# A change to a kernel

A Trainium2 kernel in raw Bass. Each change is traced through the code before it is run; then its result is given, and at the end why.

## The inputs

From the reference program:

~~~python
kernel_name = 'mk_gnn_ffn_d1_gnn_r8_5dc0b3'
~~~

The reference program's inputs, by name, type and shape:

~~~text
x: float32 [6250, 512]
src: int32 [106250]
dst: int32 [106250]
L0_gnn_Wh: float32 [4, 512, 128]
L0_gnn_att_src: float32 [4, 128]
L0_gnn_att_dst: float32 [4, 128]
L0_gnn_bias_h: float32 [4, 128]
L0_gnn_W_out: float32 [512, 512]
L0_gnn_b_out: float32 [512]
L0_gnn_gamma: float32 [512]
L0_gnn_beta: float32 [512]
L0_ffn_Wr_sp: float32 [512, 8]
L0_ffn_br_sp: float32 [8]
L0_ffn_Wr_fq: float32 [512, 8]
L0_ffn_br_fq: float32 [8]
L0_ffn_Ws1: float32 [512, 256]
L0_ffn_bs1: float32 [256]
L0_ffn_Ws2: float32 [256, 512]
L0_ffn_bs2: float32 [512]
L0_ffn_W1_sp: float32 [8, 512, 256]
L0_ffn_b1_sp: float32 [8, 256]
L0_ffn_W2_sp: float32 [8, 256, 512]
L0_ffn_b2_sp: float32 [8, 512]
L0_ffn_W1_fq: float32 [8, 512, 256]
L0_ffn_b1_fq: float32 [8, 256]
L0_ffn_W2_fq: float32 [8, 256, 512]
L0_ffn_b2_fq: float32 [8, 512]
~~~

## The kernel

This version passes the check below. Parts that the changes do not touch are left out, as marked.

~~~python
from contextlib import ExitStack
import concourse.bass as bass
from concourse import mybir
F32 = mybir.dt.float32
BF16 = mybir.dt.bfloat16
I32 = mybir.dt.int32
ALU = mybir.AluOpType
ACT = mybir.ActivationFunctionType
AX_X = mybir.AxisListType.X
P = 128
N = 6250
D = 512
KD = D // P
# ... lines 14 to 16 left out
NT = (N + P - 1) // P
NP = NT * P
LAST = N - (NT - 1) * P
GE = 256
NG = (E + GE - 1) // GE
PAD = NG * GE - E
U = NG + NT - 1
CP = 116
NC = U // CP
TU = 2 * U
SLOPE = 0.2
EPS = 1e-5
BIG = 1.0e30
FF = 256
# ... lines 31 to 37 stand in the diff
        ctx.enter_context(nc.allow_non_contiguous_dma(reason="small columns and index rows"))
        def dram(name, shape, dt=F32):
            if scratch == "Internal":
                return nc.dram_tensor(name, shape, dt).ap()
            return nc.dram_tensor("dbg_" + name, shape, dt, kind=scratch).ap()
        held = []
        def sem(name):
            held.append(nc.alloc_semaphore(name))
            return held[-1]
        def phase(run, *args):
            run(*args)
            nc.clear_and_free_semaphores(list(held))
            held.clear()
            nc.all_engine_barrier()
        def sems(name, n):
            return [sem(f"{name}{i}") for i in range(n)]
        def reused(eng, semaphore, value, n):
            if not isinstance(n, int) or n:
                eng.wait_ge(semaphore, value)
        def pipeline(eng, slots, total, stages, loops=()):
            rounds = total // slots
            def step(n, s, more=()):
                for lag, fn in (*stages, *more):
                    if s >= lag:
                        fn(n, s - lag)
                    elif not isinstance(n, int) or n:
                        fn(n - 1, s - lag + slots)
            for n in range(2):
                for s in range(slots):
                    step(n, s)
            first = 2
            for cut, more, at_cut in loops:
                with eng.Fori(first, cut) as i:
                    for s in range(slots):
                        step(i, s, more)
                at_cut()
                first = cut
            if first < rounds:
                with eng.Fori(first, rounds) as i:
                    for s in range(slots):
                        step(i, s)
            for t in range(rounds * slots, total + max(lag for lag, _ in stages)):
                for lag, fn in stages:
                    if t - lag < total:
                        fn((t - lag) // slots, (t - lag) % slots)
        def earlier(eng, semaphores, n, s, back, each=1):
            if s >= back:
                eng.wait_ge(semaphores[s - back], (n + 1) * each)
            elif not isinstance(n, int) or n:
                eng.wait_ge(semaphores[s - back + len(semaphores)], n * each)
        def sb(stack, name, shape, dt=F32):
            return stack.enter_context(nc.sbuf_tensor(name, shape, dt))
# ... lines 90 to 93 left out
        src_d = dram("src_d", [NG, GE], I32)
        dst_d = dram("dst_d", [NG, GE], I32)
        tile_d = dram("tile_d", [U], I32)
# ... lines 97 to 102 left out
        lg = sb(ctx, "lg", [P, NT, 2 * NE])
# ... lines 104 to 106 left out
        srcE = sb(edges, "srcE", [P, TU], I32)
        dlE = sb(edges, "dlE", [P, TU])
        trow = sb(edges, "trow", [1, U + 8], I32)
        hiE = sb(edges, "hiE", [P, TU])
        trow0 = sb(edges, "trow0", [1, U], I32)
        x9E = sb(edges, "x9E", [P, TU, 9])
        def constants():
            cz, ci = sem("cz"), sem("ci")
# ... lines 115 to 123 left out
        def project_nodes():
            S = 4
            with ExitStack() as c:
# ... lines 127 to 139 left out
                w_in, att_in, x_zero, passed = sem("w_in"), sem("att_in"), sem("x_zero"), sem("passedA")
                prod_ready, logits_ready = sems("prod_ready", S), sems("node_logits_ready", S)
                x_in, st_ready, mv_ready, ve_ready = sems("x_in", S), sems("st_ready", S), sems("mv_ready", S), sems("ve_ready", S)
                rstd_ready, xl_ready, xlT_ready, xT_ready = sems("rstd_ready", S), sems("xl_ready", S), sems("xlT_ready", S), sems("xT_ready", S)
                proj_ready, xp_ready, stored = sems("proj_ready", S), sems("xp_ready", S), sems("stored", S)
                def is_last(n, j):
                    return isinstance(n, int) and n * S + j == NT - 1
                with nc.Block() as block:
                    @block.sync
                    def _(sp):
                        def weights(n, j):
                            if isinstance(n, int) and n * S + j == 0:
# ... lines 152 to 155 left out
                        def load(n, j):
                            if is_last(n, j):
                                sp.wait_ge(x_zero, 1)
                                sp.dma_start(xin[0:LAST, j], a["x"][(NT - 1) * P:N, :]).then_inc(x_in[j], 16)
                            else:
                                reused(sp, xl_ready[j], n, n)
                                sp.dma_start(xin[:, j], a["x"][bass.ts(n * S + j, P), :]).then_inc(x_in[j], 16)
                        pipeline(sp, S, NT, [(0, load), (0, weights)])
                    @block.vector
                    def _(dve):
                        def stats(n, j):
                            if is_last(n, j):
# ... lines 168 to 176 left out
                        def normalise(n, j):
                            dve.wait_ge(rstd_ready[j], n + 1)
                            reused(dve, xlT_ready[j], n, n)
                            nc.vector.tensor_scalar(xl[:, j], xin[:, j], mv[:, j, 0:1], rstd[:, j, 0:1],
                                                    ALU.subtract, ALU.mult).then_inc(xl_ready[j], 1)
                        def copy_out(n, j):
                            dve.wait_ge(proj_ready[j], n + 1)
                            reused(dve, stored[j], n * 32, n)
                            reused(dve, prod_ready[j], n * 2, n)
                            nc.vector.tensor_copy(xp[:, j], psX[:, j % 2]).then_inc(xp_ready[j], 1)
                        def node_logits(n, j):
                            dve.wait_ge(prod_ready[j], n * 2 + 2)
                            nc.vector.tensor_reduce(aN[:, bass.ds(n * S + j, 1)].rearrange("p a e -> p (a e)"),
                                                    prod[:, j % 2].rearrange("p s h o -> p (s h) o"), AX_X, ALU.add).then_inc(logits_ready[j], 1)
                        pipeline(dve, S, NT, [(0, stats), (1, normalise), (3, copy_out), (4, node_logits)])
                    @block.gpsimd
                    def _(pool):
# ... lines 194 to 196 left out
                        def multiply(n, j):
                            if isinstance(n, int) and n * S + j == 0:
# ... lines 199 to 201 left out
                            for s in range(2):
                                nc.gpsimd.tensor_tensor(prod[:, j % 2, s].rearrange("p h o -> p (h o)"), xp[:, j],
                                                        att[:, s].rearrange("p h o -> p (h o)"), ALU.mult).then_inc(prod_ready[j], 1)
                        pipeline(pool, S, NT, [(0, deviation), (3, multiply)])
                    @block.tensor
                    def _(pe):
# ... lines 208 to 213 left out
                        def project(n, j):
                            if isinstance(n, int) and n * S + j == 0:
# ... lines 216 to 224 left out
                    def _(act):
# ... lines 226 to 229 left out
                        def store(n, j):
                            row = bass.ts(n * S + j, P)
                            act.wait_ge(xp_ready[j], n + 1)
                            act.dma_start(xp_d[row, :], xp[:, j]).then_inc(stored[j], 16)
                            act.wait_ge(logits_ready[j], n + 1)
                            act.dma_start(as_d[row, :], aN[:, bass.ds(n * S + j, 1), 0:H].rearrange("p a e -> p (a e)")).then_inc(stored[j], 16)
                        pipeline(act, S, NT, [(0, copy_turned), (4, store)])
                        for j in range(S):
                            act.wait_ge(stored[j], ((NT - 1 - j) // S + 1) * 32)
        def plan_units():
            with ExitStack() as c:
# ... lines 241 to 254 left out
                pad_set, edges_in, hi_in, iotas = sem("pad_set"), sem("edges_in"), sem("hi_in"), sem("iotas")
                rows_b, rows_out, lo_steps = sem("rows_b"), sem("rows_outB"), sem("lo_steps")
# ... lines 257 to 259 left out
                b1, key_b, gidx, rows_in, rows_f, tile_out, tile_in = (
                    sem("b1"), sem("key_b"), sem("gidx"), sem("rows_in"), sem("rows_f"), sem("tile_out"), sem("tile_in"))
                with nc.Block() as block:
# ... lines 263 to 300 left out
                    def _(dve):
# ... lines 302 to 320 left out
                        nc.vector.tensor_scalar(tbase[:], tu[:], float(P), None, ALU.mult).then_inc(b1, 1)
# ... lines 322 to 338 left out
        def rows_to_edges(pairs, tag):
            with ExitStack() as c:
                pt = ps(c, "pt" + tag, [P, 2, D])
                turned, copied = sem("turned" + tag), sem("copied" + tag)
# ... lines 343 to 359 left out
        def gather_logits():
            S, CU = 2, 8
            CT, VT = 2 * CU, 10
            CHUNKS = U // CU
            W = NT * H
            with ExitStack() as c:
# ... lines 366 to 377 left out
                ix = sb(c, "ixC", [P, S, CT - VT], I32)
# ... lines 379 to 381 left out
                iotas, prep, table_ready = sem("iotasC"), sem("prepC"), sem("table_ready")
                rows_in, ix_in, onehots = sems("rows_inC", S), sems("ix_inC", S), sems("onehots", S)
                dst_rows_in, dst_onehots, column_ready = sems("dst_rows_in", S), sems("dst_onehots", S), sem("column_ready")
                picked, selected, dst_picked, dst_kept = sems("picked", VT // 2), sems("selected", VT // 2), sems("dst_picked", S), sems("dst_kept", S)
                sel_read, gathered, kept, passed = sem("sel_read"), sems("gathered", S), sems("kept", S), sem("passedC")
                with nc.Block() as block:
                    @block.sync
                    def _(sp):
                        def load(n, s):
# ... lines 391 to 396 left out
                            sp.dma_start(ix[:, s], srcE[:, bass.ds((n * S + s) * CT + VT, CT - VT)]).then_inc(ix_in[s], 16)
                        pipeline(sp, S, CHUNKS, [(0, load)])
                    @block.gpsimd
                    def _(pool):
                        nc.gpsimd.iota(pidx[:], [[0, 1]], base=0, channel_multiplier=1).then_inc(iotas, 1)
                        nc.gpsimd.iota(hidx[:], [[1, NT], [0, H]], base=0, channel_multiplier=0).then_inc(iotas, 1)
                        def gather(n, s):
                            pool.wait_ge(ix_in[s], n * 16 + 16)
# ... lines 405 to 473 left out
                    def _(act):
# ... lines 475 to 485 left out
                        def keep(n, s):
                            act.wait_ge(gathered[s], n * (16 * (CT - VT)) + 16 * (CT - VT))
                            nc.scalar.copy(aE[:, bass.ds((n * S + s) * CT + VT, CT - VT), 0:H], gs[:, s]).then_inc(kept[s], 1)
# ... lines 489 to 491 left out
        def edges_to_rows():
            with ExitStack() as c:
                pt = ps(c, "ptC", [CP, 2, NC, P])
                turned, copied = sem("turnedC"), sem("copiedC")
# ... lines 496 to 512 left out
        def edge_softmax():
            with ExitStack() as c:
# ... lines 515 to 524 left out
                d1, rows_out, rows_back, car_out, car_back = (sem("d1"), sem("rows_out"), sem("rows_back"),
                                                              sem("car_out"), sem("car_back"))
                small_ready, carry_ready, logits_ready, exp_ready = sem("small_ready"), sem("carry_ready"), sem("logits_ready"), sem("exp_ready")
                self_summed = sem("self_summed")
                asv, aself, adst = aR[:, 0:H], aR[:, H:2 * H], aR[:, 2 * H:3 * H]
                with nc.Block() as block:
# ... lines 531 to 535 left out
                    def _(dve):
# ... lines 537 to 592 left out
                        for h in range(H):
                            link(nc.vector.tensor_tensor(fwd[:, h], fwd[:, h], aself[:, h], ALU.max))
                            for part in (asv, aself):
                                nc.vector.tensor_tensor(part[:, h], part[:, h], fwd[:, h], ALU.subtract).then_inc(logits_ready, 1)
# ... lines 597 to 600 left out
                    def _(act):
                        for h in range(H):
                            act.wait_ge(logits_ready, 2 * h + 2)
                            for part in (asv, aself):
                                nc.scalar.activation(part[:, h], part[:, h], ACT.Exp).then_inc(exp_ready, 1)
# ... lines 606 to 627 left out
        def aggregate():
            S, LAG = 8, 3
            UT = 2
            with ExitStack() as c:
                ix = sb(c, "ix", [P, S, UT], I32)
# ... lines 633 to 640 left out
                acc_zero, node_iota, node_row, passed = sem("acc_zero"), sem("node_iota"), sem("node_row"), sem("passedE")
                ix_in, g_in = sems("ix_in", S), sems("g_in", S * UT)
                weights_in, onehot_ready = sems("weights_in", S), sems("onehot_ready", S)
                scaled_act, scaled_dve, summed, added = sems("scaled_act", S), sems("scaled_dve", S), sems("summed", S), sems("added", S)
                def tiles(n, s):
                    return bass.ds(n * (S * UT) + s * UT, UT)
                with nc.Block() as block:
                    @block.sync
                    def _(sp):
                        def indices(n, s):
                            for k in range(UT):
                                reused(sp, g_in[s * UT + k], n * 16, n)
                            sp.dma_start(ix[:, s], srcE[:, tiles(n, s)]).then_inc(ix_in[s], 16)
                        pipeline(sp, S, U, [(0, indices)])
                    @block.gpsimd
                    def _(pool):
                        nc.gpsimd.iota(nodei[:], [[1, P]], base=0, channel_multiplier=0).then_inc(node_iota, 1)
                        def gather(n, s):
                            pool.wait_ge(ix_in[s], n * 16 + 16)
# ... lines 660 to 667 left out
                    def _(dve):
# ... lines 669 to 674 left out
                        ZT = -(-(NT - 1) // (2 * S))
                        def zero(n, s):
                            if isinstance(n, int) and n < 2:
                                first = 1 + (n * S + s) * ZT
                                nc.vector.memset(acc[:, first:min(NT, first + ZT)], 0.0).then_inc(acc_zero, 1)
# ... lines 680 to 689 left out
                        def scale(n, s):
                            for k in range(UT):
                                dve.wait_ge(g_in[s * UT + k], n * 16 + 16)
                                for h in range(2, H):
                                    nc.vector.tensor_scalar(g[:, s, k, h], g[:, s, k, h], x9[:, s, k, h:h + 1], None,
                                                            ALU.mult).then_inc(scaled_dve[s], 1)
# ... lines 696 to 740 left out
        def finish_nodes():
            S = 6
            with ExitStack() as c:
# ... lines 744 to 769 left out
                w_in, wT_turned, wT_ready, sums_ready = sem("w_inF"), sem("wT_turned"), sem("wT_ready"), sem("sums_ready")
                x_in, x_zero, passed = sems("x_inF", S), sem("x_zeroF"), sem("passedF")
                self_added, hh_ready, hT_turned, hT_ready = sems("self_added", S), sems("hh_ready", S), sems("hT_turned", S), sems("hT_ready", S)
                y_summed, y_ready, st_ready, mv_ready = sems("y_summed", S), sems("y_readyF", S), sems("st_readyF", S), sems("mv_readyF", S)
                ve_ready, rstd_ready, norm_steps = sems("ve_readyF", S), sems("rstd_readyF", S), sems("norm_steps", S)
                b_summed, b_ready, b_split, b_in = sem("b_summed"), sem("b_ready"), sem("b_split"), sem("b_in")
                xb_ready, x1_ready, x1b_ready = sems("xb_ready", S), sems("x1_ready", S), sems("x1b_ready", S)
                xl_ready, xl_turned, x2T_ready = sems("xl_readyF", S), sems("xl_turned", S), sems("x2T_ready", S)
                lg_summed, lg_ready, x2T_stored = sems("lg_summed", S), sems("lg_ready", S), sems("x2T_stored", S)
                xl_stored, z_stored = sems("xl_stored", S), sems("z_stored", S)
                LOADS = 8
                def is_last(n, j):
                    return isinstance(n, int) and n * S + j == NT - 1
                with nc.Block() as block:
                    @block.sync
                    def _(sp):
                        sp.dma_start(wo, a["W_out"].rearrange("(k p) i -> p k i", p=P)).then_inc(w_in, 16)
                        for b, bank in enumerate(("sp", "fq")):
                            sp.dma_start(wr[:, :, b * NE:(b + 1) * NE], a["Wr_" + bank].rearrange("(k p) e -> p k e", p=P)).then_inc(w_in, 16)
# ... lines 789 to 793 left out
                        def load(n, j):
# ... lines 795 to 797 left out
                            if is_last(n, j):
                                sp.wait_ge(x_zero, 1)
                                sp.dma_start(xin[0:LAST, j], a["x"][(NT - 1) * P:N, :]).then_inc(x_in[j], 16)
# ... lines 801 to 804 left out
                        def store(n, j):
                            sp.wait_ge(xl_ready[j], n + 1)
                            sp.dma_start(xl_d[bass.ts(n * S + j, P), :], xl[:, j % 3]).then_inc(xl_stored[j], 16)
                            sp.wait_ge(x1b_ready[j], n + 1)
                            sp.dma_start(z_d[bass.ts(n * S + j, P), :], x1b[:, j % 3]).then_inc(z_stored[j], 16)
                        pipeline(sp, S, NT, [(0, load), (S - 1, store)])
                    @block.gpsimd
                    def _(pool):
# ... lines 813 to 820 left out
                        def deviation(which):
                            def fn(n, j):
# ... lines 823 to 826 left out
                                nc.gpsimd.tensor_tensor(rstd[:, j, which, 1:2], ve[:, j, which, 1:2], rstd[:, j, which, 0:1],
                                                        ALU.mult).then_inc(rstd_ready[j], 1)
# ... lines 829 to 835 left out
                    def _(dve):
# ... lines 837 to 841 left out
                        nc.vector.tensor_scalar(rsum[:], accs[:, :, 8:9].to_broadcast([P, NT, H]), -1.0, 1.0, ALU.mult, ALU.add).then_inc(sums_ready, 1)
# ... lines 843 to 877 left out
                        def residual(n, j):
                            dve.wait_ge(y_ready[j], n + 1)
                            nc.vector.tensor_tensor(y[:, j % 2], y[:, j % 2], row["gamma"][:], ALU.mult).then_inc(norm_steps[j], 1)
# ... lines 881 to 930 left out
                    def _(act):
# ... lines 932 to 937 left out
                        def scale_heads(n, j):
                            act.wait_ge(self_added[j], n * 4 + 4)
                            for h in range(H):
                                cols = slice(h * HD, (h + 1) * HD)
                                nc.scalar.activation(xp[:, j, cols], xp[:, j, cols], ACT.Copy, scale=rsum[:, bass.ds(n * S + j, 1), h]).then_inc(hh_ready[j], 1)
# ... lines 943 to 952 left out
                        def copy_rows(n, j):
# ... lines 954 to 958 left out
                            act.dma_start(x2T_d[bass.ts(n * S + j, P), :], x2T[:, j % 2]).then_inc(x2T_stored[j], 16)
                        def copy_logits(n, j):
                            act.wait_ge(lg_summed[j], n + 1)
                            nc.scalar.copy(lg[:, bass.ds(n * S + j, 1)].rearrange("p a e -> p (a e)"), psR[:, 0, 0:2 * NE]).then_inc(lg_ready[j], 1)
                        pipeline(act, S, NT, [(3, normalise_out), (5, copy_rows), (4, normalise_residual), (6, copy_logits),
                                               (0, scale_heads), (0, copy_heads)])
                        for j in range(S):
                            for stored in (xl_stored, z_stored, x2T_stored):
                                act.wait_ge(stored[j], 16 * ((NT - 1 - j) // S + 1))
        def route():
            B2 = 2 * NE
            with ExitStack() as c:
# ... lines 971 to 982 left out
                br_in = sem("br_in")
# ... lines 984 to 1004 left out
                free = rec[:, NE:].rearrange("p e c -> p (e c)")
                xT, z = free[:, 0:S * D].rearrange("p (s d) -> p s d", d=D), free[:, S * D:2 * S * D].rearrange("p (s d) -> p s d", d=D)
                free = free[:, 2 * S * D:]
                ws1, ws2 = free[:, 0:KD * FF].rearrange("p (k f) -> p k f", f=FF), free[:, KD * FF:KD * FF + FF // P * D].rearrange("p (k o) -> p k o", o=D)
                free = free[:, KD * FF + FF // P * D:]
                ys, free = free[:, 0:2 * D].rearrange("p (s d) -> p s d", d=D), free[:, 2 * D:]
# ... lines 1011 to 1013 left out
                ws_in, xT_in, z_in = sem("ws_in"), sems("xT_inG", S), sems("z_inG", S)
                up_summed, hs_ready, down_summed = sems("up_summedG", S), sems("hs_ready", S), sems("down_summedG", S)
                ys_ready, z_ready, z_stored = sems("ys_ready", S), sems("z_ready", S), sems("z_storedG", S)
                staged, scattered = sems("staged", S), sems("scattered", S)
                g1, gz, g2, g3, g4, filled = sem("g1"), sem("gz"), sem("g2"), sem("g3"), sem("g4"), sem("filled")
                e_ready, e_done, perm_in, passed = sem("e_ready"), sem("e_done"), sem("perm_in"), sem("passedG")
# ... lines 1020 to 1022 left out
                def total_on(eng, unit, first):
                    def fn(n, j):
                        if (isinstance(n, int) and n < 2) == first:
                            eng.wait_ge(z_in[j], n * 16 + 16)
# ... lines 1027 to 1029 left out
                with nc.Block() as block:
                    @block.gpsimd
                    def _(pool):
                        nc.gpsimd.iota(iota8[:], [[0, 2], [1, NE]], base=0, channel_multiplier=0).then_inc(gz, 1)
                        nc.gpsimd.iota(prow[:], [[0, 1]], base=0, channel_multiplier=1).then_inc(gz, 1)
                        nc.gpsimd.iota(toki[:], [[P, NT]], base=0, channel_multiplier=1).then_inc(gz, 1)
                        nc.gpsimd.iota(jrow[:], [[1, ET]], base=0, channel_multiplier=0).then_inc(gz, 1)
# ... lines 1037 to 1043 left out
                        def scatter(n, j):
                            pool.wait_ge(staged[j], n * 2 + 2)
                            pool.sem_inc(passed, 1)
                            for b in range(2):
                                pool.indirect_dma_start(perm_d, bass.IndirectOffsetOnAxis(ap=idx[:, j, b:b + 1], axis=0),
                                                        tok[:, j:j + 1], None, bounds_check=2 * ET * P - 1,
                                                        oob_is_err=False).then_inc(scattered[j], 16)
                        pipeline(pool, S, NT, [(0, total_on(pool, nc.gpsimd, True)), (4, scatter)])
                    @block.sync
                    def _(sp):
                        for b, bank in enumerate(("sp", "fq")):
                            sp.dma_start(br[:, b * NE:(b + 1) * NE], a["br_" + bank].partition_broadcast(P)).then_inc(br_in, 16)
# ... lines 1056 to 1060 left out
                        def load(n, j):
                            tile = bass.ts(n * S + j, P)
                            reused(sp, up_summed[j], n, n)
                            sp.dma_start(xT[:, j], x2T_d[tile, :]).then_inc(xT_in[j], 16)
                            reused(sp, z_stored[j], n * 16, n)
                            sp.dma_start(z[:, j], z_d[tile, :]).then_inc(z_in[j], 16)
                        def load_expert(n, j):
                            if j == S - 1:
                                load_weights(sp, "sp", NE - 1 - n if isinstance(n, int) else n - 2)
                        pipeline(sp, S, NT, [(0, load), (0, load_expert)])
# ... lines 1071 to 1075 left out
                    def _(act):
                        act.wait_ge(ws_in, 48)
                        def exp(n, j):
                            if isinstance(n, int) and n * S + j == 1:
                                act.wait_ge(e_ready, 1)
                                nc.scalar.activation(ex[:], ex[:], ACT.Exp).then_inc(e_done, 1)
                        def gelu(n, j):
# ... lines 1083 to 1091 left out
                        def store(n, j):
                            act.wait_ge(z_ready[j], n + 1)
                            act.dma_start(z_d[bass.ts(n * S + j, P), :], z[:, j]).then_inc(z_stored[j], 16)
                        pipeline(act, S, NT, [(0, gelu), (1, copy_down), (0, exp), (3, store)])
# ... lines 1096 to 1098 left out
                    def _(pe):
                        def count(n, j):
                            if not isinstance(n, int) or n * S + j != 3:
# ... lines 1102 to 1123 left out
                        pipeline(pe, S, NT, [(0, count), (0, up), (1, down)])
                    @block.vector
                    def _(dve):
# ... lines 1127 to 1134 left out
                        link(nc.vector.tensor_scalar(real[:], far[:], float(LAST), None, ALU.is_lt))
                        link(nc.vector.tensor_scalar(far[:], real[:], -30000.0, 30000.0, ALU.mult, ALU.add))
# ... lines 1137 to 1140 left out
                        link(nc.vector.tensor_tensor(ohb, lgb, mx[:].unsqueeze(2).to_broadcast([P, 2 * NT, NE]), ALU.subtract))
                        link(nc.vector.tensor_copy(ex[:], oh[:]))
                        nc.vector.memset(slotf[:], 0.0).then_inc(e_ready, 1)
                        link(nc.vector.tensor_scalar(oh[:], oh[:], 0.0, -float(NE), ALU.is_equal, ALU.mult))
                        link(nc.vector.tensor_tensor(oh[:], oh[:], iota8f[:].unsqueeze(1).to_broadcast([P, NT, B2]), ALU.add))
                        link(nc.vector.tensor_reduce(mx[:], ohb, AX_X, ALU.min))
                        link(nc.vector.tensor_tensor(ohb, ohb, mx[:].unsqueeze(2).to_broadcast([P, 2 * NT, NE]), ALU.is_equal))
                        nc.vector.tensor_scalar(oh[:, NT - 1], oh[:, NT - 1], real[:, 0:1], None, ALU.mult).then_inc(g2, 1)
                        dve.wait_ge(e_done, 1)
                        link(nc.vector.tensor_reduce(gate[:], exb, AX_X, ALU.add))
                        link(nc.vector.reciprocal(gate[:], gate[:]))
# ... lines 1152 to 1156 left out
                        for k in range(B2):
                            link(nc.vector.tensor_tensor_scan(pre[:, :, k], ones[:, 0:NT], tot[:, :, k], 0.0, ALU.mult, ALU.add))
# ... lines 1159 to 1164 left out
                        for b in range(2):
                            link(nc.vector.tensor_tensor_scan(ends[:, b], ones[:, 0:NE], nt[:, b * NE:(b + 1) * NE], 0.0, ALU.mult, ALU.add))
                            link(nc.vector.tensor_tensor(base[:, b * NE:(b + 1) * NE], ends[:, b], nt[:, b * NE:(b + 1) * NE], ALU.subtract))
                            link(nc.vector.tensor_scalar(base[:, b * NE:(b + 1) * NE], base[:, b * NE:(b + 1) * NE], float(P), float(b * ET * P),
                                                         ALU.mult, ALU.add))
                        cumb = cum[:].rearrange(banks, b=2)
                        link(nc.vector.tensor_tensor(tot[:], cum[:], oh[:], ALU.mult))
                        link(nc.vector.tensor_reduce(posf[:], tot[:].rearrange(banks, b=2), AX_X, ALU.add))
                        link(nc.vector.tensor_tensor(cum[:], cum[:], base[:].unsqueeze(1).to_broadcast([P, NT, B2]), ALU.add))
                        link(nc.vector.tensor_tensor(cum[:], cum[:], oh[:], ALU.mult))
                        link(nc.vector.tensor_reduce(slotf[:], cumb, AX_X, ALU.add))
                        link(nc.vector.tensor_copy(slot[:].rearrange("p t b -> p (t b)"), slotf[:]))
                        link(nc.vector.tensor_scalar(slotf[:, 2 * NT - 2:2 * NT], slotf[:, 2 * NT - 2:2 * NT], far[:, 0:1], None, ALU.add))
                        link(nc.vector.tensor_copy(sci[:], slotf[:]))
                        link(nc.vector.scalar_tensor_tensor(gate[:], posf[:], float(CAP), gate[:], ALU.is_lt, ALU.mult))
                        link(nc.vector.tensor_copy(jrowf[:], jrow[:]))
                        for b in range(2):
                            link(nc.vector.tensor_tensor(ecmp[:, b], ends[0:1, b].unsqueeze(1).to_broadcast([1, ET, NE]),
                                                         jrowf[:].unsqueeze(2).to_broadcast([1, ET, NE]), ALU.is_le))
                            link(nc.vector.tensor_reduce(ef[:, b], ecmp[:, b], AX_X, ALU.add))
                            link(nc.vector.tensor_scalar(ef[:, b], ef[:, b], float(NE - 1), float(b * NE), ALU.min, ALU.add))
                        link(nc.vector.tensor_copy(erow[0:1, 4:], ef[:].rearrange("a b j -> a (b j)")))
                        def stage(n, j):
                            reused(dve, scattered[j], n * 32, n)
                            nc.vector.tensor_copy(idx[:, j], sci[:, bass.ds((n * S + j) * 2, 2)]).then_inc(staged[j], 1)
                            nc.vector.tensor_copy(tok[:, j:j + 1], toki[:, bass.ds(n * S + j, 1)]).then_inc(staged[j], 1)
                        pipeline(dve, S, NT, [(0, total_on(dve, nc.vector, False)), (0, stage)])
        def experts():
            S = 4
            UP, DOWN = 1, 3
            with ExitStack() as c:
                ix = sb(c, "ixH", [P, S], I32)
# ... lines 1197 to 1206 left out
                ix_in, x_in, x_turned, xT_ready = sems("ix_inH", S), sems("x_inH", S), sems("x_turnedH", S), sems("xT_readyH", S)
                up_summed, h_biased, h_ready, h_turned = sems("up_summedH", S), sems("h_biased", S), sems("h_readyH", S), sems("h_turned", S)
                hT_ready, down_summed, y_ready, y_stored = sems("hT_readyH", S), sems("down_summedH", S), sems("y_readyH", S), sems("y_storedH", S)
                passed, second_in = sem("passedH"), sem("second_in")
                def experts_of(eng):
                    window = []
                    def load(first, count):
                        return nc.values_load_multi_w_load_instructions(
                            erow[0:1, bass.ds(first, count)], [eng.engine], min_val=0, max_val=2 * NE - 1,
                            skip_runtime_bounds_check_because="a count of ends, held to the bank's experts")[1]
                    def load_round(n, j):
                        if j == 0 and not isinstance(n, int):
                            window[:] = load(n * S, 2 * S)
                    def expert(n, j, lag):
                        if isinstance(n, int):
                            return load(S + n * S + j, 1)[0]
                        return window[S + j] if j + lag < S else window[j]
# ... lines 1224 to 1233 stand in the diff
                def first_bank(eng):
                    eng.wait_ge(banks_in, 64 * NE)
                    return [(ET // S, (), lambda: eng.wait_ge(second_in, 64 * NE))]
                def with_parts(part, before=nothing):
                    return [(FIRST, (), before), (FIRST + 1, [(0, lambda n, j: part(True, n, j))], nothing),
                            (ROUNDS, [(0, lambda n, j: part(False, n, j))], nothing)]
                with nc.Block() as block:
                    @block.sync
                    def _(sp):
                        def load_expert(n, j):
                            if j == 0:
                                load_weights(sp, "fq", n - 2, second_in)
                        def indices(n, j):
                            reused(sp, x_in[j], n * 16, n)
                            sp.dma_start(ix[:, j:j + 1], perm[:, bass.ds(n * S + j, 1)]).then_inc(ix_in[j], 16)
                        def load_part(first, n, j):
                            if not first:
# ... lines 1251 to 1258 stand in the diff
                    @block.gpsimd
                    def _(pool):
                        def gather(n, j):
                            pool.wait_ge(ix_in[j], n * 16 + 16)
                            reused(pool, x_turned[j], n, n)
                            pool.sem_inc(passed, 1)
                            pool.indirect_dma_start(xr[:, j], None, xl_d, bass.IndirectOffsetOnAxis(ap=ix[:, j:j + 1], axis=0)
                                                    ).then_inc(x_in[j], 16)
                        def gather_part(first, n, j):
                            pool.wait_ge(part_ix_in[j], (n - FIRST + 1) * 16)
                            if not first:
                                pool.wait_ge(part_ready[j], n - FIRST)
                            pool.sem_inc(passed, 1)
                            pool.indirect_dma_start(part_y[:, j], None, y_d[0:ET * P, :], bass.IndirectOffsetOnAxis(ap=part_ix[:, j:j + 1], axis=0)
                                                    ).then_inc(part_y_in[j], 16)
                        def outputs_stored():
                            for j in range(S):
                                pool.wait_ge(y_stored[j], ET // S * 16)
                        pipeline(pool, S, 2 * ET, [(0, gather)], with_parts(gather_part, outputs_stored))
                    @block.tensor
                    def _(pe):
# ... lines 1280 to 1287 left out
                        def up(n, j):
                            e = expert(n, j, UP)
# ... lines 1290 to 1301 left out
                        def down(n, j):
                            e = expert(n, j, DOWN)
# ... lines 1304 to 1309 left out
                        pipeline(pe, S, 2 * ET, [(0, load_round), (0, turn_rows), (UP, up), (2, turn_hidden), (DOWN, down)], second_bank)
                    @block.scalar
                    def _(act):
                        def copy_rows(n, j):
                            act.wait_ge(x_turned[j], n + 1)
                            earlier(act, up_summed, n, j, 2)
                            nc.scalar.copy(xT[:, j % 2], psT[:, j % 2]).then_inc(xT_ready[j], 1)
                        def gelu(n, j):
                            act.wait_ge(h_biased[j], n + 1)
                            earlier(act, h_turned, n, j, 2)
                            nc.scalar.activation(hr[:, j % 2], hp[:, j % 2], ACT.Gelu).then_inc(h_ready[j], 1)
# ... lines 1321 to 1332 stand in the diff
                        second_bank = first_bank(dve)
                        load_round, expert = experts_of(dve)
                        def bias_up(n, j):
                            e = expert(n, j, UP)
                            dve.wait_ge(up_summed[j], n + 1)
                            earlier(dve, h_ready, n, j, 2)
                            nc.vector.tensor_tensor(hp[:, j % 2], psU[:, j % 2, 0:FF], b1[:, e], ALU.add).then_inc(h_biased[j], 1)
                        def copy_hidden(n, j):
                            dve.wait_ge(h_turned[j], n + 1)
                            earlier(dve, down_summed, n, j, 2)
                            nc.vector.tensor_copy(hT[:, j % 2], psH[:, j % 2, 0:FF]).then_inc(hT_ready[j], 1)
                        def bias_down(n, j):
                            e = expert(n, j, DOWN)
                            dve.wait_ge(down_summed[j], n + 1)
                            earlier(dve, y_stored, n, j, 2, each=16)
                            nc.vector.tensor_tensor(y[:, j % 2], psD[:, j % 2], b2[:, e], ALU.add).then_inc(y_ready[j], 1)
# ... lines 1349 to 1407 stand in the diff
        phase(constants)
        aN = sb(edges, "aN", [P, NT, 2 * H])
        phase(project_nodes)
        if phases >= 2:
            with ExitStack() as soft:
                dstR = sb(soft, "dstR", [CP, NC, GE])
                dlR = sb(soft, "dlR", [CP, NC, GE])
                tbase = sb(soft, "tbase", [CP, NC])
                with ExitStack() as raw:
                    srcR = sb(raw, "srcR", [CP, NC, GE])
                    hiR = sb(raw, "hiR", [CP, NC, GE])
                    srcRi = sb(raw, "srcRi", [CP, NC, GE], I32)
                    dstRi = sb(raw, "dstRi", [CP, NC, GE], I32)
                    phase(plan_units)
                    phase(rows_to_edges, ((srcR, srcE[:]), (hiR, hiE[:]), (dlR, dlE[:])), "B")
                aR, rest = acc[0:CP, 0:3 * H * NC * GE], acc[0:CP, 3 * H * NC * GE:]
                aR = aR.rearrange("p (j q e) -> p j q e", j=3 * H, q=NC)
                aE = acc[:, 3 * H * NC * GE:3 * H * NC * GE + TU * 3 * H].rearrange("p (t j) -> p t j", t=TU)
                phase(gather_logits)
                phase(edges_to_rows)
                parts = rest[:, 0:12 * NC * GE].rearrange("p (j q e) -> p j q e", j=12, q=NC)
                fwd, bwd, penv, last1, penf, penb = parts[:, 0:H], parts[:, H:2 * H], parts[:, 8], parts[:, 9], parts[:, 10], parts[:, 11]
                phase(edge_softmax)
                phase(rows_to_edges, [(aR[:, h], x9E[:, :, h]) for h in range(2 * H)] + [(last1, x9E[:, :, 8])], "D")
                if scratch != "Internal" and phases == 2:
                    x9_d = dram("x9_d", [P, TU, 9])
                    with nc.Block() as block:
                        @block.sync
                        def _(sp):
                            x9o = sem("x9o")
                            sp.dma_start(x9_d, x9E[:]).then_inc(x9o, 16)
                            sp.wait_ge(x9o, 16)
        if phases >= 3:
            xl_d = dram("xl_d", [NP, D])
            x2T_d = dram("x2T_d", [NP, D])
            z_d = dram("z_d", [NP, D])
            y_d = dram("y_d", [2 * ET * P, D])
            perm_d = dram("perm_d", [2 * ET * P, 1], I32)
            with sums:
                with edges:
                    acc = acc[:].rearrange("p (t d) -> p t d", d=D)
                    phase(aggregate)
                if scratch != "Internal" and phases == 3:
                    acc_d, accs_d = dram("acc_d", [P, NT, D]), dram("accs_d", [P, NT, 9])
                    with nc.Block() as block:
                        @block.sync
                        def _(sp):
                            x9o = sem("x9o")
# ... lines 1456 to 1458 left out
                if phases > 3:
                    phase(finish_nodes)
            if phases > 4:
                gate = sb(ctx, "gate", [P, 2 * NT])
                slot = sb(ctx, "slot", [P, NT, 2], I32)
                perm = sb(ctx, "perm", [P, 2 * ET], I32)
                erow = sb(ctx, "erow", [1, 4 + 2 * ET], I32)
                with ExitStack() as weights:
                    rec = sb(weights, "rec", [P, 2 * NE, KD * FF + FF // P * D + FF + D])
                    W2, B1, B2 = KD * FF, KD * FF + FF // P * D, KD * FF + FF // P * D + FF
                    w1 = rec[:, :, 0:W2].rearrange("p e (k f) -> p e k f", f=FF)
                    w2 = rec[:, :, W2:B1].rearrange("p e (k o) -> p e k o", o=D)
                    b1, b2 = rec[:, :, B1:B2], rec[:, :, B2:]
                    banks_in = ctx.enter_context(nc.semaphore("banks_in"))
                    def load_weights(eng, bank, e, signal=banks_in):
                        to, e = bass.ds(e + NE * (bank == "fq"), 1), bass.ds(e, 1)
                        for rows, k in ((w1, "W1_"), (w2, "W2_")):
                            eng.dma_start(rows[:, to].rearrange("p e k f -> p (e k) f"), a[k + bank][e].rearrange("e (k p) f -> p (e k) f", p=P)
                                          ).then_inc(signal, 16)
                        for rows, k in ((b1, "b1_"), (b2, "b2_")):
# ... lines 1479 to 1486 stand in the diff
        "br_fq": "L0_ffn_br_fq", "Ws1": "L0_ffn_Ws1", "bs1": "L0_ffn_bs1", "Ws2": "L0_ffn_Ws2", "bs2": "L0_ffn_bs2",
        "W1_sp": "L0_ffn_W1_sp", "b1_sp": "L0_ffn_b1_sp", "W2_sp": "L0_ffn_W2_sp", "b2_sp": "L0_ffn_b2_sp",
        "W1_fq": "L0_ffn_W1_fq", "b1_fq": "L0_ffn_b1_fq", "W2_fq": "L0_ffn_W2_fq", "b2_fq": "L0_ffn_b2_fq"}
SCRATCH, PHASES = "Internal", 9
def kernel(**inputs):
    import numpy as np
    import concourse.bacc as bacc
# ... lines 1494 to 1499 left out
    out = nc.dram_tensor("out_x", (N, D), F32, kind="ExternalOutput").ap()
# ... lines 1501 to 1503 left out
~~~

## The check

Each version is built for the chip and then run in the instruction-level simulator with its race detector on. The run must end, and the outputs must be finite and agree with the reference within bounds. A version can fail by a data race, a semaphore race, a deadlock, NaN or inf, wrong values, a read of memory that it has not written, or a refusal by the build. The simulator fills memory that was never written with NaN and refuses most reads of bytes that still belong to an earlier tile.

## Change 1, to the kernel above

~~~diff
--- before.py
+++ after.py
@@ -31,7 +31,7 @@
 NE = 8
 CAP = 5120
 ET = NT + NE - 1
-SUMMED = NT - 1
+SUMMED = 40
 assert NC * CP == U
 def build(nc, a, out, scratch="Internal", phases=9):
     with ExitStack() as ctx:
@@ -1224,10 +1224,10 @@
                     return load_round, expert
                 ROUNDS, FIRST = 2 * ET // S, 2 * ET // S - SUMMED // S
                 free = rec[:, 0:NE].rearrange("p e c -> p (e c)")
-                part_y, part_z = (free[:, k * S * D:(k + 1) * S * D].rearrange("p (s d) -> p s d", d=D) for k in range(2))
+                part_y = free[:, SUMMED * D:(SUMMED + S) * D].rearrange("p (s d) -> p s d", d=D)
                 part_ix = sb(c, "part_ix", [P, S], I32)
                 part_ix_in, part_y_in, part_z_in = sems("part_ix_in", S), sems("part_y_in", S), sems("part_z_in", S)
-                part_ready, part_stored = sems("part_ready", S), sems("part_stored", S)
+                part_ready = sems("part_ready", S)
                 assert ET % S == 0 and SUMMED % S == 0 and FIRST >= ET // S + 2 and SUMMED < NT
                 def nothing():
                     pass
@@ -1251,8 +1251,9 @@
                                 sp.wait_ge(part_y_in[j], (n - FIRST) * 16)
                             sp.dma_start(part_ix[:, j:j + 1], slot[:, bass.ds((n - FIRST) * S + j, 1), 0]).then_inc(part_ix_in[j], 16)
                             if not first:
-                                sp.wait_ge(part_stored[j], (n - FIRST) * 16)
-                            sp.dma_start(part_z[:, j], z_d[bass.ts((n - FIRST) * S + j, P), :]).then_inc(part_z_in[j], 16)
+                                sp.wait_ge(part_ready[j], n - FIRST)
+                            sp.dma_start(sums_z[:, bass.ds((n - FIRST) * S + j, 1)].rearrange("p a d -> p (a d)"),
+                                         z_d[bass.ts((n - FIRST) * S + j, P), :]).then_inc(part_z_in[j], 16)
                         pipeline(sp, S, 2 * ET, [(0, indices)], [
                             (2 + NE, [(0, load_expert)], nothing),
                             *with_parts(load_part, lambda: sp.wait_ge(y_ready[S - 1], ET // S))])
@@ -1321,12 +1322,8 @@
                         def store(n, j):
                             act.wait_ge(y_ready[j], n + 1)
                             act.dma_start(y_d[bass.ts(n * S + j, P), :], y[:, j % 2]).then_inc(y_stored[j], 16)
-                        def store_part(first, n, j):
-                            act.wait_ge(part_ready[j], n - FIRST + 1)
-                            act.dma_start(z_d[bass.ts((n - FIRST) * S + j, P), :], part_z[:, j]).then_inc(part_stored[j], 16)
-                        pipeline(act, S, 2 * ET, [(0, copy_rows), (UP, gelu), (DOWN, store)], with_parts(store_part))
+                        pipeline(act, S, 2 * ET, [(0, copy_rows), (UP, gelu), (DOWN, store)])
                         for j in range(S):
-                            act.wait_ge(part_stored[j], 16 * (SUMMED // S))
                             act.wait_ge(y_stored[j], 16 * (2 * ET // S))
                     @block.vector
                     def _(dve):
@@ -1349,59 +1346,72 @@
                         def add_part(first, n, j):
                             dve.wait_ge(part_z_in[j], (n - FIRST + 1) * 16)
                             dve.wait_ge(part_y_in[j], (n - FIRST + 1) * 16)
-                            nc.vector.scalar_tensor_tensor(part_z[:, j], part_y[:, j], gate[:, bass.ds(((n - FIRST) * S + j) * 2, 1)], part_z[:, j],
+                            total = sums_z[:, bass.ds((n - FIRST) * S + j, 1)].rearrange("p a d -> p (a d)")
+                            nc.vector.scalar_tensor_tensor(total, part_y[:, j], gate[:, bass.ds(((n - FIRST) * S + j) * 2, 1)], total,
                                                            ALU.mult, ALU.add).then_inc(part_ready[j], 1)
                         pipeline(dve, S, 2 * ET, [(0, load_round), (UP, bias_up), (2, copy_hidden), (DOWN, bias_down)],
                                  second_bank + with_parts(add_part))
         def combine():
-            S = 6
-            assert SUMMED == NT - 1
+            S, REST = 6, NT - SUMMED
+            assert REST <= 2 * S
             with ExitStack() as c:
-                ix = sb(c, "ixI", [P, S, 2], I32)
-                yb = sb(c, "yb", [P, S, 2, D])
-                z = sb(c, "zI", [P, S, D])
-                ix_in, y_in, z_in = sems("ix_inI", S), sems("y_inI", S), sems("z_inI", S)
+                ix = sb(c, "ixI", [P, S], I32)
+                free = rec[:, NE:].rearrange("p e c -> p (e c)")
+                yb, y0, zr = (free[:, k * D:(k + m) * D].rearrange("p (s d) -> p s d", d=D)
+                              for k, m in ((0, S), (S, REST), (S + REST, REST)))
+                ix_in, y_in, y0_in, z_in = sems("ix_inI", S), sems("y_inI", S), sems("y0_inI", REST), sem("z_inI")
                 part, o_ready, stored, passed = sem("partI"), sems("o_ready", S), sems("storedI", S), sem("passedI")
-                def is_last(n, s):
-                    return isinstance(n, int) and n * S + s == NT - 1
+                def tile_at(n, s):
+                    q = n * S + s
+                    return (SUMMED + q, True) if isinstance(q, int) and q < REST else (q - REST, False)
+                def total_of(n, s):
+                    t, rest = tile_at(n, s)
+                    return zr[:, t - SUMMED] if rest else sums_z[:, bass.ds(t, 1)].rearrange("p a d -> p (a d)")
                 with nc.Block() as block:
                     @block.sync
                     def _(sp):
+                        sp.dma_start(zr, z_d[SUMMED * P:, :].rearrange("(t p) d -> p t d", p=P)).then_inc(z_in, 16)
                         def load(n, s):
                             reused(sp, y_in[s], n * 16, n)
-                            sp.dma_start(ix[:, s], slot[:, bass.ds(n * S + s, 1)].rearrange("p a b -> p (a b)")).then_inc(ix_in[s], 16)
-                            reused(sp, stored[s], n * 16, n)
-                            sp.dma_start(z[:, s], z_d[bass.ts(n * S + s, P), :]).then_inc(z_in[s], 16)
+                            t, _ = tile_at(n, s)
+                            sp.dma_start(ix[:, s:s + 1], slot[:, bass.ds(t, 1), 1]).then_inc(ix_in[s], 16)
                         pipeline(sp, S, NT, [(0, load)])
                     @block.gpsimd
                     def _(pool):
                         def gather(n, s):
+                            t, rest = tile_at(n, s)
+                            if rest:
+                                pool.indirect_dma_start(y0[:, t - SUMMED], None, y_d, bass.IndirectOffsetOnAxis(ap=slot[:, t, 0:1], axis=0)
+                                                        ).then_inc(y0_in[t - SUMMED], 16)
                             pool.wait_ge(ix_in[s], n * 16 + 16)
                             reused(pool, o_ready[s], n, n)
                             pool.sem_inc(passed, 1)
-                            for b in (1, 0) if is_last(n, s) else (1,):
-                                pool.indirect_dma_start(yb[:, s, b], None, y_d, bass.IndirectOffsetOnAxis(ap=ix[:, s, b:b + 1], axis=0)
-                                                        ).then_inc(y_in[s], 16)
+                            pool.indirect_dma_start(yb[:, s], None, y_d, bass.IndirectOffsetOnAxis(ap=ix[:, s:s + 1], axis=0)
+                                                    ).then_inc(y_in[s], 16)
                         pipeline(pool, S, NT, [(0, gather)])
                     @block.vector
                     def _(dve):
+                        dve.wait_ge(z_in, 16)
                         def add(n, s):
-                            dve.wait_ge(z_in[s], n * 16 + 16)
-                            dve.wait_ge(y_in[s], n * 16 + (32 if is_last(n, s) else 16))
-                            first, second = (gate[:, bass.ds((n * S + s) * 2 + b, 1)] for b in range(2))
-                            if is_last(n, s):
-                                nc.vector.scalar_tensor_tensor(z[:, s], yb[:, s, 0], first, z[:, s], ALU.mult, ALU.add).then_inc(part, 1)
-                                dve.wait_ge(part, 1)
-                            nc.vector.scalar_tensor_tensor(z[:, s], yb[:, s, 1], second, z[:, s], ALU.mult, ALU.add).then_inc(o_ready[s], 1)
+                            t, rest = tile_at(n, s)
+                            total = total_of(n, s)
+                            first, second = (gate[:, bass.ds(t * 2 + b, 1)] for b in range(2))
+                            if rest:
+                                dve.wait_ge(y0_in[t - SUMMED], 16)
+                                nc.vector.scalar_tensor_tensor(total, y0[:, t - SUMMED], first, total, ALU.mult, ALU.add).then_inc(part, 1)
+                                dve.wait_ge(part, t - SUMMED + 1)
+                            dve.wait_ge(y_in[s], n * 16 + 16)
+                            nc.vector.scalar_tensor_tensor(total, yb[:, s], second, total, ALU.mult, ALU.add).then_inc(o_ready[s], 1)
                         pipeline(dve, S, NT, [(0, add)])
                     @block.scalar
                     def _(act):
                         def store(n, s):
                             act.wait_ge(o_ready[s], n + 1)
-                            if is_last(n, s):
-                                act.dma_start(out[(NT - 1) * P:N, :], z[0:LAST, s]).then_inc(stored[s], 16)
+                            t, _ = tile_at(n, s)
+                            if isinstance(t, int) and t == NT - 1:
+                                act.dma_start(out[(NT - 1) * P:N, :], total_of(n, s)[0:LAST]).then_inc(stored[s], 16)
                             else:
-                                act.dma_start(out[bass.ts(n * S + s, P), :], z[:, s]).then_inc(stored[s], 16)
+                                act.dma_start(out[bass.ts(t, P), :], total_of(n, s)).then_inc(stored[s], 16)
                         pipeline(act, S, NT, [(0, store)])
                         for s in range(S):
                             act.wait_ge(stored[s], 16 * ((NT - 1 - s) // S + 1))
@@ -1479,8 +1489,9 @@
                             eng.dma_start(rows[:, to].rearrange("p e f -> p (e f)"), a[k + bank][e].rearrange("e f -> (e f)").partition_broadcast(P)
                                           ).then_inc(signal, 16)
                     phase(route)
+                    sums_z = rec[:, 0:NE].rearrange("p e c -> p (e c)")[:, 0:SUMMED * D].rearrange("p (t d) -> p t d", d=D)
                     phase(experts)
-                phase(combine)
+                    phase(combine)
 _INS = {"x": "x", "src": "src", "dst": "dst", "Wh": "L0_gnn_Wh", "att_src": "L0_gnn_att_src", "att_dst": "L0_gnn_att_dst",
         "bias_h": "L0_gnn_bias_h", "W_out": "L0_gnn_W_out", "b_out": "L0_gnn_b_out", "gamma": "L0_gnn_gamma",
         "beta": "L0_gnn_beta", "Wr_sp": "L0_ffn_Wr_sp", "br_sp": "L0_ffn_br_sp", "Wr_fq": "L0_ffn_Wr_fq",
~~~

### Trace

1. The hunks, in order.
   - `SUMMED` goes from 48 to 40.
   - In `experts`, `part_z` and `part_stored` go. `part_y` moves to columns `SUMMED * D` onward of `rec[:, 0:NE]`.
   - `load_part` writes `sums_z` at tile `(n - FIRST) * S + j` and waits on `part_ready`, not `part_stored`.
   - `store_part` and its final wait leave the scalar queue.
   - `add_part` accumulates in `sums_z`.
   - `combine` is rewritten: `ix` is one column per slot, and `yb`, `y0`, `zr` are views of `rec[:, NE:]`. `tile_at` does tiles 40..48 first, and `y0_in` (9 semaphores) and a single `z_in` appear.
   - `sums_z` is defined before `phase(experts)`, and `phase(combine)` moves inside the `weights` stack.

2. Constants. NT = 49, LAST = 106, ET = 56, and S = 4 in `experts`. ROUNDS = 28 and FIRST = 28 - 10 = 18. The assert needs 56 % 4 = 0, 40 % 4 = 0, 18 >= 16 and 40 < 49, and all hold. The cuts are 14, 18, 19, 28 for vector, 18, 19, 28 for pool and 10, 18, 19, 28 for sync. All increase.

3. Do the views fit? One expert row is 1024 + 1024 + 256 + 512 = 2816 floats, so eight make 22528 = 44 * 512. `sums_z` takes 0..20479 and `part_y` takes (40 + 4) * 512 = 22528 as its end, an exact fit with no overlap. In `combine`, 6 + 9 + 9 = 24 rows of 512 is 12288 of 22528, in the other half. `sums_z` is not touched by those views.

4. Does `sums_z` overwrite first-bank weights that are still in use? The new target covers all eight experts' rows. Before round 18 the sync queue runs `sp.wait_ge(y_ready[S - 1], ET // S)`, so `y_ready[3] >= 14`, meaning `bias_down` of tile 55 finished. That instruction waited `down_summed`, so the PE reads of `w1` and `w2` for tiles 0..55 are over. The Trainium skill's TensorE page has matmuls complete in program order, and its PSUM page calls the VectorE queue strict FIFO, so the earlier `b1` and `b2` reads precede it. Later tiles use experts `b * NE` and up with b = 1, that is 8..15. The pool's `part_y` gathers wait `y_stored[j] >= 224` for all four j, which is later than the same point. Ordered.

5. `load_part` by hand, j = 0. At n = 18 (`first`): `part_ix` load and `sums_z` tile 0 load, each +16. The pool waits 16, gathers, and `add_part` waits 16 and 16, then `part_ready[0]` = 1. At n = 19: sync waits `part_y_in[0] >= 16`, loads `part_ix`, waits `part_ready[0] >= 1`, and loads tile 4. The pool waits `part_ready >= 1` before refilling `part_y`. At n = 27, j = 3: tile 39, waits of 9, the last value 10 * 16. Tiles 0..39 are covered exactly once.

6. Could two loads in flight meet one wait on `part_z_in[j]`? Each `sums_z` tile is private, so data alone would not need the `part_ready` wait, but the semaphore would. The second load is issued only after the vector engine has passed its wait for the first, because `part_ready` comes from the add behind that wait. `part_ix_in` is guarded in the same manner through `part_y_in`. Closed.

7. Did the removed `store_part` carry a needed wait? Its waits were `part_ready` on the scalar queue and `part_stored` at the end. No DMA now increments `part_stored`, and nothing names it. The scalar queue becomes one loop 2..28 with the same stage arithmetic. At the phase end `part_z_in`, `part_y_in` and `part_ix_in` have each been waited to their final value, and `y_stored` is waited. No store of `z_d` is left in flight. The removed dependence only loosens sync, so no cycle is added.

8. `tile_at` in `combine`, S = 6. Rounds 0 and 1 are Python integers: q = 0..8 give t = 40..48 with `rest`, and q = 9, 10, 11 give t = 0, 1, 2. The loop n = 2..7 gives t = 3..38. The tail q = 48 (n = 8, s = 0) gives t = 39. Every tile occurs once. In the loop q is an expression, so `isinstance(q, int)` sends it to `q - REST`, whose subtraction form is already seen in `n - FIRST`. t = 48 is an integer, so the partial store of 106 rows is selected; other stores end at row 6144.

9. Who writes the bytes read? `zr` comes from `z_d[5120:]`, 1152 rows = 9 * 128, last written in `route`; the vector queue waits `z_in >= 16` first. `sums_z` comes from the experts phase, behind `all_engine_barrier`. `y0` uses `slot[:, t, 0:1]`, an int32 [P, 1] with static t, the shape already used as `idx[:, j, b:b + 1]`; each has its own semaphore. Is the last tile's padding in bounds? Its `oh` rows are zeroed, so the slot sums to 0, a written row of `y_d`, and `slot` is copied before `far` is added. In bounds.

10. Slot reuse in `combine`. `ix[:, s]` is rewritten after `y_in[s] >= n * 16`, which ends the previous gather. `yb[:, s]` is refilled after `o_ready[s] >= n`. The old `stored` wait protected `z[:, s]`; `total` is now a separate place per tile, so nothing overwrites it before the store reads it. For q = 8, the first add raises `part` to 9 and `dve.wait_ge(part, 9)` orders the read-after-write, as the VectorE page asks. `first` for bank 0 and `second` for bank 1 match `y0` and `yb`.

11. Is the final `stored` wait exact when stores overlap? s = 0 occurs at n = 0..8, so 9 * 16 = 144, and `(48 // 6 + 1) * 16` = 144. s = 1 gives 8 * 16. A wait for the whole total admits no partial mix, the concern the DMA page raises for shared semaphores.

12. Operands and space. The in-place `scalar_tensor_tensor` reads two SBUF tensors starting at partition 0 and a [P, 1] gate. `combine` adds 24 bytes beside `rec`, against buffers removed, well below what `experts` holds beside it.

13. Weighing: the riskiest new access is the `sums_z` load over the first bank's weights, closed by `sp.wait_ge(y_ready[S - 1], ET // S)`. Next comes `combine` without the `stored` reuse wait, closed by per-tile totals. No fault is found, and the forecast is a pass; the residue is the builder's handling of several register-based operands in one vector instruction.

Verdict before the run: it passes the check (chance of passing: 88 in 100).

### Result

The version passed the check.

## Why change 1 passed

A near version failed with a semaphore race:

~~~text
SemaphoreRace: DVE (I-10987) waits for semaphore $159 part_z_in0 >= 16, which can be met by SP (I-8962) (incremented it to 16) and also by SP (I-9018) (incremented it to 32): on hardware the wait may pass after either.
~~~

From that version to this one:

~~~diff
--- before.py
+++ after.py
@@ -1251,4 +1251,6 @@
                                 sp.wait_ge(part_y_in[j], (n - FIRST) * 16)
                             sp.dma_start(part_ix[:, j:j + 1], slot[:, bass.ds((n - FIRST) * S + j, 1), 0]).then_inc(part_ix_in[j], 16)
+                            if not first:
+                                sp.wait_ge(part_ready[j], n - FIRST)
                             sp.dma_start(sums_z[:, bass.ds((n - FIRST) * S + j, 1)].rearrange("p a d -> p (a d)"),
                                          z_d[bass.ts((n - FIRST) * S + j, P), :]).then_inc(part_z_in[j], 16)
~~~

The easiest place to break is the reuse of `part_z_in[j]` in `load_part`. In the old code `sp.wait_ge(part_stored[j], (n - FIRST) * 16)` stood before the load. `store_part` waited on `part_ready`, so that wait also proved that the vector engine had passed its wait on the previous load. The change gives every tile its own place in `sums_z`, so overwriting no longer threatens the data. The semaphore is still shared by all rounds of one j.

`sp.wait_ge(part_ready[j], n - FIRST)` keeps it right. `add_part` increments `part_ready[j]` only after it has waited on `part_z_in[j]`. The load that raises the count to 32 is therefore issued after the wait for 16 has passed.

The near version lacks exactly these two lines. Sync then has only `sp.wait_ge(part_y_in[j], (n - FIRST) * 16)`, which proves a gather has landed and says nothing of the `part_z_in` wait or of the previous `part_z_in` load having landed. The message shows DVE waiting for `part_z_in0 >= 16`, which can be met by the SP increments to 16 and to 32. The rule comes from that message. The Trainium skill's DMA page gives the hardware ground: two DMAs in flight on one semaphore can fill each other's count.

The trace in hindsight. The forecast was right. Step 6 decided it: it noted that "data alone would not need the `part_ready` wait, but the semaphore would", which is the fault the near run reports. Step 13 ranks the overwrite of the first bank's weights as the riskiest access, while the near run points at the `part_z_in` wait. That ranking was a judgement, and both places were closed. The pass settles, for the simulator, the doubt over register-based operands in one vector instruction and the exact fit of `part_y` at 22528 floats. Step 12's space comparison rested partly on buffers in left-out lines.

To carry over. When a change gives each transfer its own destination and drops the wait that guarded the old buffer, check that the semaphore still shared by those transfers has its next increment ordered after the consumer's wait on the previous one, or after the increments which that wait counts.
